# A change to a kernel

A Trainium2 kernel in raw Bass. Each change is traced through the code before it is run; then its result is given, and at the end why.

## The inputs

From the reference program:

~~~python
kernel_name = 'mk_hybrid_d1_jaxref_r8_cb97f6'
~~~

The reference program's inputs, by name, type and shape:

~~~text
L0_attn_a_x: float32 [8, 512, 128]
L0_attn_a_wq: float32 [128, 128]
L0_attn_a_bq: float32 [128]
L0_attn_a_wk: float32 [128, 128]
L0_attn_a_bk: float32 [128]
L0_attn_a_wv: float32 [128, 128]
L0_attn_a_bv: float32 [128]
L0_attn_a_wp: float32 [128, 128]
L0_attn_a_bp: float32 [128]
L0_attn_b_W_attn: float32 [128, 384]
L0_attn_b_b_attn: float32 [384]
L0_attn_b_W_proj: float32 [128, 128]
L0_attn_b_b_proj: float32 [128]
L0_ffn_Wq: float32 [128, 512]
L0_ffn_Wk: float32 [128, 512]
L0_ffn_Ws: float32 [128, 40]
L0_ffn_Wd: float32 [128, 40]
L0_ffn_Wv: float32 [5, 128, 64]
L0_ffn_Wo: float32 [5, 64, 128]
~~~

## The kernel

This version passes the check below. Parts that the changes do not touch are left out, as marked.

~~~python
import numpy as np
import concourse.bass as bass
from concourse import mybir
from contextlib import ExitStack
def attention_and_mixture(nc, x, wa, wp, ba, bv, bp, tab, wqk, wgv, wo, ident_in, mask_in, out):
    F32, F32R, BF = mybir.dt.float32, mybir.dt.float32r, mybir.dt.bfloat16
    ALU, ACT, AX = mybir.AluOpType, mybir.ActivationFunctionType, mybir.AxisListType
    B, T, C = x.shape
    P = 128
    NT = T // P
    ROUNDS = wa.shape[0]
    UNITS = ROUNDS * B
    LAST = UNITS + 3
    EPS = 1e-5
    HA, DA = 16, C // 16
    GA = 4
    SA = HA // GA
    SCALE_A = float(1.0 / np.sqrt(np.float32(DA)))
    SPLITS_Q = (0, 1, 0, 1, 2, 0)
    SPLITS_K = (0, 0, 1, 1, 0, 2)
    NSP = len(SPLITS_Q)
    ROWS_P1 = 96
    ROWS_P2 = ROWS_P1 + 2
    HF, DF, E = 8, 64, wo.shape[0] // 64
    GF = 2
    SF = HF // GF
    SCALE_F = float(DF) ** -0.5
    PAIRS = HF // 2
    NG = 2 * HF * E
    NX = E * DF
    ZCH = [(0, 128), (128, 256), (256, NX)]
# ... lines 32 to 40 left out
    NA_B = len(BANKS_A1)
    NF_B = GF * NT
    ctx = ExitStack()
    with ctx:
        def sb(name, shape, dt=F32):
            return ctx.enter_context(nc.sbuf_tensor(name, shape, dt))
        def pb(name, dt=F32):
            return ctx.enter_context(nc.psum_tensor(name, [P, 512], dt))
        class Signal:
            def __init__(self, name, per, unit=1, times=UNITS):
                self.sem = ctx.enter_context(nc.semaphore(name))
                self.per, self.unit, self.times = per, unit, times
                self.first = per * unit
            def at(self, j, n, lag=0):
                value = j * self.first + ((1 - lag) * self.per + n) * self.unit
                return min(max(value, 0), (self.times + 1) * self.first)
        ident = sb("ident", [P, P])
# ... lines 58 to 64 left out
        tab_s = sb("tab_s", [P, 2, T])
        xl = sb("xl", [P, NT, C])
        xr = sb("xr", [P, NT, C])
        xn = sb("xn", [P, NT, C])
        xnT = sb("xnT", [C, T])
# ... lines 70 to 74 left out
        parts = sb("parts", [P, 2, 3, T], BF)
        Qs = sb("Qs", [ROWS_P2, HA, T], BF)
        Ks = sb("Ks", [ROWS_P2, HA, T], BF)
        Vs = sb("Vs", [P, NT, HA, DA + 1])
        nmaxA = sb("nmaxA", [P, HA, NT])
        nmb = sb("nmb", [P, 2, GA, NT], BF)
        mrowA = sb("mrowA", [2 * GA * NT, P], BF)
        PT = sb("PT", [P, 2, NA_B, 512])
# ... lines 83 to 86 left out
        res = sb("res", [P, NT, C])
        wqk_s = sb("wqk_s", [P, 2 * HF * DF])
        wgv_s = sb("wgv_s", [P, NG + NX])
        wo_s = sb("wo_s", [P, 3, C])
        Qf = sb("Qf", [P, PAIRS, T])
        Kf = sb("Kf", [P, PAIRS, T])
        Pq = sb("Pq", [P, 2, GF * NT, T])
        gate = sb("gate", [P, E, NT, 2 * HF])
        xv = sb("xv", [P, NT, NX])
        beaten_by = sb("beaten_by", [P, E, NT, 2 * HF], BF)
        wv_s = sb("wv_s", [P, E, NT, HF])
# ... lines 98 to 106 left out
        Z = sb("Z", [P, NT, E, DF])
        ztmp = sb("ztmp", [P, 2, NT, E, DF])
        maskf = ztmp[:, 0, 0, 0:2, :].rearrange("p a b -> p (a b)")
        VBUF = 4
        vtmp = ztmp[:, :, :, :, :].rearrange("p b t e d -> p (b t e d)")[:, 0:VBUF * HF * DF].rearrange(
            "p (j h d) -> p j h d", j=VBUF, h=HF)
        ZT = parts[:, :, :, :].rearrange("p q c t -> p (q c t)").bitcast(F32).rearrange("p (c t) -> p c t", c=3)
        S1 = [pb("S1a"), pb("S1b"), pb("S1c")]
        S2 = [pb("S2a"), pb("S2b")]
        Y = pb("Y")
# ... lines 117 to 122 left out
                   "rows0", "F k2", "F k3"]
        M1_USES = ["YT6",
                   "YT7", "ZT0", "ZT2",
                   "YT0", "A q",
                   "YT1", "A k",
                   "YT2",
                   "YT3", "A v", "A out",
                   "YT4", "F gate0", "F gate2", "F q0", "F q1",
                   "YT5", "F q2", "F q3"]
        N_BANKS = [NA_B] * SA + [NF_B] * SF
        NS = SA + SF
        STEPS = NA_B
        F_STEPS = [(6, 8), (6, 9), (7, 6), (7, 8)]
        V_STEPS = [(s, b) for s, bs in ((1, (8, 9)), (2, (1, 3, 5, 8)), (3, (0, 2, 4, 7)), (4, (0, 1, 3, 4, 5, 6, 7)),
                                        (5, (0, 1, 2)))
                   for b in bs]
        N1 = sum(N_BANKS)
        AHEAD = 2
        BEFORE2 = [sum(N_BANKS[:s]) for s in range(NS)]
        BEFORE1 = [sum(N_BANKS[i % NS] for i in range(AHEAD, AHEAD + s)) for s in range(NS)]
        m0_filled = Signal("m0_filled", len(M0_USES), times=LAST)
        m0_drained = Signal("m0_drained", len(M0_USES), times=LAST)
        m1_filled = Signal("m1_filled", len(M1_USES), times=LAST)
        m1_drained = Signal("m1_drained", len(M1_USES), times=LAST)
        s1_filled = Signal("s1_filled", N1, times=LAST)
        s1_read = Signal("s1_read", SA * NA_B, times=LAST)
        s2_filled = Signal("s2_filled", N1, times=LAST)
        exps_done = Signal("exps_done", N1, times=LAST)
        y_filled = Signal("y_filled", NS, times=LAST)
        y_copied = Signal("y_copied", NS, times=LAST)
        NSET = 6
        consts_loaded = Signal("consts_loaded", NSET, 16)
        x_copied = Signal("x_copied", B, 16)
        consts_cast = Signal("consts_cast", 2)
        dve_init = Signal("dve_init", 6)
        xlA_loaded = Signal("xlA_loaded", 1, 16)
        xrA_loaded = Signal("xrA_loaded", 3, 16)
        xrF_loaded = Signal("xrF_loaded", 1, 16)
        resA_stored = Signal("resA_stored", 1, 16)
        resF_stored = Signal("resF_stored", 1, 16)
        wa_loaded = Signal("wa_loaded", 4, 16)
        scattered = Signal("scattered", 2 * NSP, 16)
        rowsA_in = Signal("rowsA_in", 2 * SA, 16)
        maxF_ready = Signal("maxF_ready", SF * NF_B)
        expF_done = Signal("expF_done", SF * NF_B)
        resA_ready = Signal("resA_ready", 1)
        resF_ready = Signal("resF_ready", 1)
        varA_ready = Signal("varA_ready", 1)
        varF_ready = Signal("varF_ready", 1)
        rstdA_ready = Signal("rstdA_ready", 1)
        rstdF_ready = Signal("rstdF_ready", 1)
        xnA_ready = Signal("xnA_ready", 1)
        xnF_ready = Signal("xnF_ready", 1)
        rot_ready = Signal("rot_ready", 2)
        part0_ready = Signal("part0_ready", 2)
        rest1_ready = Signal("rest1_ready", 2)
        part1_ready = Signal("part1_ready", 2)
        part2_ready = Signal("part2_ready", 2)
        nmb_ready = Signal("nmb_ready", SA)
        masked = Signal("masked", SA * NA_B)
        sig_e = Signal("sig_e", 1)
        v_mult = Signal("v_mult", NT * E)
        v_acc = Signal("v_acc", NT * (E - 1))
        z_mult = Signal("z_mult", HF)
        z_acc = Signal("z_acc", HF - 1)
# ... lines 188 to 194 left out
        def bank(use):
            return M0 if use in M0_USES else M1
        def is_full(use):
            return (m0_filled if use in M0_USES else m1_filled).sem
        def is_free(use):
            return (m0_drained if use in M0_USES else m1_drained).sem
        def filled(k, use, lag=0):
            uses, signal = (M0_USES, m0_filled) if use in M0_USES else (M1_USES, m1_filled)
            return signal.sem, signal.at(k, uses.index(use) + 1, lag)
        def drained(k, use, lag=0):
            uses, signal = (M0_USES, m0_drained) if use in M0_USES else (M1_USES, m1_drained)
            return signal.sem, signal.at(k, uses.index(use) + 1, lag)
        def free_for(k, use, lag=0):
            uses, signal = (M0_USES, m0_drained) if use in M0_USES else (M1_USES, m1_drained)
            return signal.sem, signal.at(k, uses.index(use), lag)
        def s1_free(k, n):
            if n <= 0:
                return (s1_read.sem, s1_read.at(k, n, 0))
            slot = max(i for i in range(NS) if BEFORE1[i] < n)
            group, b = (slot + AHEAD) % NS, n - BEFORE1[slot]
            if group >= SA:
                return expF_done.sem, expF_done.at(k, (group - SA) * NF_B + b, 2)
            done = sum(N_BANKS[(i + AHEAD) % NS] for i in range(slot) if (i + AHEAD) % NS < SA) + b
            return s1_read.sem, s1_read.at(k, done)
        def parts_of(j):
            return dict(a=0 <= j - 1 < UNITS, f=0 <= j - 2 < UNITS, f_end=0 <= j - 3 < UNITS, a_prep=0 <= j < UNITS,
                        f_prep=0 <= j - 1 < UNITS)
        block = ctx.enter_context(nc.Block())
        @block.sync
        def _(sp):
            for s in (xlA_loaded, xrA_loaded, xrF_loaded, resA_stored, resF_stored, wa_loaded, scattered,
                      rowsA_in):
                sp.sem_inc(s.sem, s.first)
            for b in range(B):
                sp.dma_start(out[b], x[b]).then_inc(x_copied.sem, 16)
            sp.dma_start(ident[:, :], ident_in).then_inc(consts_loaded.sem, 16)
            sp.dma_start(maskf, mask_in).then_inc(consts_loaded.sem, 16)
            sp.dma_start(wqk_s[:, :], wqk).then_inc(consts_loaded.sem, 16)
            sp.dma_start(wgv_s[:, :], wgv).then_inc(consts_loaded.sem, 16)
            sp.dma_start(wo_s[:, 0:2, :], wo[0:256, :].rearrange("(c p) n -> p c n", p=P)).then_inc(consts_loaded.sem, 16)
            sp.dma_start(wo_s[0:NX - 256, 2, :], wo[256:NX, :]).then_inc(consts_loaded.sem, 16)
            sp.wait_ge(x_copied.sem, 16 * B)
            sp.wait_ge(dve_init.sem, dve_init.per)
            def stream(u):
                return out[u % B].rearrange("(t p) c -> p t c", p=P)
            def iteration(j, a, f, f_end, a_prep, f_prep):
                def rows(group):
                    sp.wait_ge(*drained(j, f"rows{group}"))
                    for i in range(2):
                        sp.dma_start(Qs[ROWS_P1 + i:ROWS_P1 + i + 1, GA * group:GA * group + GA, :],
                                     mrowA[i * GA * NT:(i + 1) * GA * NT, :]).then_inc(rowsA_in.sem, 16)
                if f_end:
                    sp.wait_ge(resA_ready.sem, resA_ready.at(j, 1, 2))
                    sp.dma_start(xr[:, :, :], stream(j - 3)).then_inc(xrF_loaded.sem, 16)
                if a:
                    rows(1)
                if a_prep:
                    sp.wait_ge(xnA_ready.sem, xnA_ready.at(j, 1, 1))
                    sp.wait_ge(resF_stored.sem, resF_stored.at(j, 1, 4))
                    sp.dma_start(xl[:, :, :], stream(j)).then_inc(xlA_loaded.sem, 16)
                    sp.wait_ge(*drained(j, "A v", 1))
                    for dst, src in ((wa_s, wa), (ba_s, ba), (bv_s, bv), (tab_s, tab)):
                        dst = dst[:, :] if len(dst.shape) == 2 else dst[:, :, :]
                        sp.dma_start(dst, src[j // B]).then_inc(wa_loaded.sem, 16)
                if a:
                    rows(2)
                if f_end:
                    sp.wait_ge(resF_ready.sem, resF_ready.at(j, 1, 3))
                    sp.dma_start(stream(j - 3), res[:, :, :]).then_inc(resF_stored.sem, 16)
                if a:
                    sp.wait_ge(resF_ready.sem, resF_ready.at(j, 1, 3))
                    sp.wait_ge(resA_ready.sem, resA_ready.at(j, 1, 2))
                    sp.dma_start(xr[:, :, :], stream(j - 1)).then_inc(xrA_loaded.sem, 16)
                    sp.dma_start(wp_s[:, :], wp[(j - 1) // B]).then_inc(xrA_loaded.sem, 16)
                    sp.dma_start(bp_s[:, :], bp[(j - 1) // B]).then_inc(xrA_loaded.sem, 16)
                    rows(3)
                if a_prep:
                    sp.wait_ge(s2_filled.sem, s2_filled.at(j, BEFORE2[SA]))
                    for qk, (dst, order) in enumerate(((Qs, SPLITS_Q), (Ks, SPLITS_K))):
                        sp.wait_ge(part2_ready.sem, part2_ready.at(j, qk + 1))
                        for r in range(NSP):
                            sp.dma_start(dst[DA * r:DA * r + DA, :, :],
                                         parts[:, qk, order[r], :]).then_inc(scattered.sem, 16)
                if a:
                    sp.wait_ge(resA_ready.sem, resA_ready.at(j, 1, 1))
                    sp.dma_start(stream(j - 1), res[:, :, :]).then_inc(resA_stored.sem, 16)
                if a_prep:
                    rows(0)
            for j in range(LAST):
                iteration(j, **parts_of(j))
            sp.wait_ge(resF_stored.sem, resF_stored.at(UNITS - 1, 1))
        @block.tensor
        def _(pe):
            for s in (m0_filled, m1_filled, s1_filled, s2_filled, y_filled):
                pe.sem_inc(s.sem, s.first)
            pe.wait_ge(consts_loaded.sem, 16 * NSET)
            pe.wait_ge(dve_init.sem, dve_init.per)
            pe.wait_ge(consts_cast.sem, consts_cast.per)
            def iteration(j, a, f, f_end, a_prep, f_prep):
                def skip(use):
                    pe.wait_ge(*free_for(j, use))
                    pe.sem_inc(is_full(use), 1)
                    pe.sem_inc(is_free(use), 1)
                def pass1(slot, b):
                    group, n = (slot + AHEAD) % NS, BEFORE1[slot] + b + 1
                    t = S1[(n - 1) % len(S1)]
                    if group >= SA and b % GF:
                        return
# ... lines 303 to 308 left out
                        return
                    if group == 0 and b == 0:
                        pe.wait_ge(scattered.sem, scattered.at(j, 2 * NSP))
                    if group == SA and b == 0:
                        pe.wait_ge(*drained(j, "F q3", 1))
                        pe.wait_ge(*drained(j, "F k3", 1))
                    pe.wait_ge(*s1_free(j, (n if group < SA else n + 1) - len(S1)))
                    if group < SA:
                        for h, qt, col in BANKS_A1[b]:
                            hh, keys = GA * group + h, (qt + 1) * P
                            nc.tensor.matmul(t[:, col:col + keys], Qs[0:ROWS_P1, hh, qt * P:keys],
                                             Ks[0:ROWS_P1, hh, 0:keys], start=True, stop=False)
                            last = nc.tensor.matmul(t[:, col + qt * P:col + keys], identb[:, :], maskb[:, :],
                                                    start=False, stop=True)
                        last.then_inc(s1_filled.sem, 1)
                    else:
                        pair, qt = group - SA, b // GF
                        for h in range(GF):
                            own = slice(DF * h, DF * h + DF)
                            nc.tensor.matmul(S1[(n - 1 + h) % len(S1)][:, :], Qf[own, pair, qt * P:qt * P + P],
                                             Kf[own, pair, :], start=True, stop=True).then_inc(s1_filled.sem, 1)
                def pass2(slot, b):
                    n = BEFORE2[slot] + b + 1
                    t = S2[(n - 1) % len(S2)]
                    if not (a if slot < SA else f):
                        if b == 0:
                            pe.wait_ge(exps_done.sem, exps_done.at(j, n - 1))
                            pe.sem_inc(s2_filled.sem, N_BANKS[slot])
                            pe.sem_inc(exps_done.sem, N_BANKS[slot])
                        return
                    if b == 0 and slot < SA:
                        pe.wait_ge(rowsA_in.sem, rowsA_in.at(j, 2 * slot + 2, 1))
                    pe.wait_ge(exps_done.sem, exps_done.at(j, n - len(S2)))
                    if slot < SA:
                        for h, kt, col in BANKS_A2[b]:
                            hh = GA * slot + h
                            last = nc.tensor.matmul(t[:, col:col + T - kt * P], Ks[0:ROWS_P2, hh, kt * P:kt * P + P],
                                                    Qs[0:ROWS_P2, hh, kt * P:T], start=True, stop=True)
                    else:
                        pe.wait_ge(expF_done.sem, expF_done.at(j, NF_B * (slot - SA) + b + 1, 2))
                        for kt in range(NT):
                            last = nc.tensor.transpose(t[:, kt * P:kt * P + P], Pq[:, slot % 2, b, kt * P:kt * P + P],
                                                       ident[:, :])
                    last.then_inc(s2_filled.sem, 1)
                def has_values(slot):
                    return f_end if slot == 0 else a if slot <= SA else f
                def values(slot, kt):
                    group = (slot - 1) % NS
                    if not has_values(slot):
                        if kt == 0:
                            pe.wait_ge(y_copied.sem, y_copied.at(j, slot))
                            pe.sem_inc(y_filled.sem, 1)
                            pe.sem_inc(y_copied.sem, 1)
                        return
                    if kt == 0:
                        pe.wait_ge(y_copied.sem, y_copied.at(j, slot))
                    if group < SA:
                        through = max(b for b in range(NA_B) if any(t <= kt for _, t, _ in BANKS_A2[b]))
                        pe.wait_ge(masked.sem, masked.at(j, NA_B * group + through + 1, 1))
                        if kt == 0:
                            if group == 0:
# ... lines 370 to 384 left out
                    if kt == NT - 1:
                        last.then_inc(y_filled.sem, 1)
                def rows(group):
                    use = f"rows{group}"
                    if not (a_prep if group == 0 else a):
                        return skip(use)
                    pe.wait_ge(*free_for(j, use))
                    t = bank(use)
                    pe.wait_ge(nmb_ready.sem, nmb_ready.at(j, group + 1, 1 if group else 0))
                    nc.tensor.transpose(t[:, :].bitcast(BF)[0:2 * GA * NT, 0:P],
                                        nmb[:, :, :, :].rearrange("p j h t -> p (j h t)"),
                                        identb[:, :]).then_inc(is_full(use), 1)
                def value_transposes(slot):
                    use = f"YT{(slot - 2) % NS}"
                    if not (f_end if slot < 2 else a if slot < 2 + SA else f):
                        return skip(use)
                    pe.wait_ge(y_copied.sem, y_copied.at(j, slot))
                    pe.wait_ge(*free_for(j, use))
                    t = bank(use)
                    for i in range(NT):
                        last = nc.tensor.transpose(t[:, i * P:(i + 1) * P], ySB[:, i * P:(i + 1) * P], ident[:, :])
                    last.then_inc(is_full(use), 1)
# ... lines 407 to 428 left out
                def a_project_values():
                    if not a_prep:
                        return skip("A v")
                    pe.wait_ge(*free_for(j, "A v"))
                    t = bank("A v")
                    for i in range(NT):
                        last = nc.tensor.matmul(t[:, i * C:(i + 1) * C], xnT[:, i * P:(i + 1) * P], wa_s[:, 4, :],
                                                start=True, stop=True)
                    last.then_inc(is_full("A v"), 1)
                def a_y_transposes():
                    if not a:
                        return skip("A yNT")
                    pe.wait_ge(*drained(j, f"YT{SA - 1}"))
                    pe.wait_ge(*free_for(j, "A yNT"))
                    t = bank("A yNT")
                    for i in range(NT):
                        last = nc.tensor.transpose(t[:, i * P:(i + 1) * P], yN[:, i, :], ident[:, :])
                    last.then_inc(is_full("A yNT"), 1)
                def a_output():
                    if not a:
                        return skip("A out")
                    pe.wait_ge(xrA_loaded.sem, xrA_loaded.at(j, 3, 1))
                    pe.wait_ge(*drained(j, "A yNT"))
                    pe.wait_ge(*free_for(j, "A out"))
                    t = bank("A out")
                    for i in range(NT):
                        last = nc.tensor.matmul(t[:, i * C:(i + 1) * C], yT[:, i * P:(i + 1) * P], wp_s[:, :],
                                                start=True, stop=True)
                    last.then_inc(is_full("A out"), 1)
                def f_project(p):
                    for i, use in enumerate((f"F q{p}", f"F k{p}")):
                        if not f_prep:
                            skip(use)
                            continue
                        pe.wait_ge(*free_for(j, use))
                        t = bank(use)
                        w0 = i * HF * DF + p * P
                        nc.tensor.matmul(t[:, :], wqk_s[:, w0:w0 + P], xnT[:, :], start=True,
                                         stop=True).then_inc(is_full(use), 1)
                def f_gates(i):
                    use = f"F gate{i}"
                    if not f_prep:
                        return skip(use)
                    pe.wait_ge(*free_for(j, use))
                    if i == 0:
                        pe.wait_ge(*drained(j, "F xnT"))
                    t = bank(use)
                    nc.tensor.matmul(t[:, 0:NG + NX], xnT[:, i * P:(i + 1) * P], wgv_s[:, :],
                                     start=True, stop=True).then_inc(is_full(use), 1)
                def z_transposes(c):
                    use = f"ZT{c}"
                    if not f_end:
                        return skip(use)
                    if c == 0:
                        pe.wait_ge(z_acc.sem, z_acc.at(j, HF - 1, 3))
                    lo, hi = ZCH[c]
                    pe.wait_ge(*free_for(j, use))
                    t = bank(use)
                    for i in range(NT):
                        zi = Z[:, i, :, :].rearrange("p e d -> p (e d)")
                        last = nc.tensor.transpose(t[0:hi - lo, i * P:(i + 1) * P], zi[:, lo:hi], ident[:, :])
                    last.then_inc(is_full(use), 1)
                def f_output():
                    if not f_end:
                        return skip("F out")
                    pe.wait_ge(*drained(j, "ZT2"))
                    pe.wait_ge(*drained(j, "ZT1"))
                    pe.wait_ge(*free_for(j, "F out"))
                    t = bank("F out")
                    for i in range(NT):
                        for c, (lo, hi) in enumerate(ZCH):
                            last = nc.tensor.matmul(t[:, i * C:(i + 1) * C], ZT[0:hi - lo, c, i * P:(i + 1) * P],
                                                    wo_s[0:hi - lo, c, :], start=(c == 0), stop=(c == 2))
                    last.then_inc(is_full("F out"), 1)
                for slot in range(NS):
                    for b in range(STEPS):
# ... lines 505 to 530 left out
                        if b == 3 and (slot + 1) % NS < SA:
                            rows((slot + 1) % NS)
                        if at == (6, 5):
                            f_gates(0)
# ... lines 535 to 549 left out
        def _(act):
            for s in (exps_done, expF_done, y_copied, part0_ready, part1_ready, sig_e):
                act.sem_inc(s.sem, s.first)
            act.wait_ge(consts_loaded.sem, 16 * NSET)
            nc.scalar.activation(identb[:, :], ident[:, :], ACT.Copy).then_inc(consts_cast.sem, 1)
            nc.scalar.activation(maskb[:, :], maskf, ACT.Copy).then_inc(consts_cast.sem, 1)
            def iteration(j, a, f, f_end, a_prep, f_prep):
                def drain(use, dst, src):
                    act.wait_ge(*filled(j, use))
                    nc.scalar.activation(dst, src, ACT.Copy).then_inc(is_free(use), 1)
# ... lines 560 to 573 left out
                def exps_f(slot, b):
                    g, n = slot + AHEAD - SA, BEFORE1[slot] + b + 1
                    qt, h = divmod(b, GF)
                    act.wait_ge(maxF_ready.sem, maxF_ready.at(j, NF_B * g + b + 1, 2))
                    if g == 0 and b == 0:
                        act.wait_ge(mix_chain.sem, mix_chain.at(j, 1, 3))
                    nc.scalar.activation(Pq[:, g % 2, b, :], S1[(n - 1) % len(S1)][:, :], ACT.Exp,
                                         bias=nmaxF[:, GF * g + h, qt:qt + 1],
                                         accum_out=denF[:, qt, GF * g + h:GF * g + h + 1]).then_inc(expF_done.sem, 1)
                def rows(group):
                    if not (a_prep if group == 0 else a):
                        return
                    act.wait_ge(rowsA_in.sem, rowsA_in.at(j, 2 * group, 1 if group else 0))
                    drain(f"rows{group}", mrowA[:, :], bank(f"rows{group}")[:, :].bitcast(BF)[0:2 * GA * NT, 0:P])
                def part0(qk):
                    act.wait_ge(rot_ready.sem, rot_ready.at(j, qk + 1))
                    if qk == 0:
                        act.wait_ge(scattered.sem, scattered.at(j, 0))
                    nc.scalar.activation(parts[:, qk, 0, :], rot, ACT.Copy).then_inc(part0_ready.sem, 1)
                def part1(qk):
                    act.wait_ge(rest1_ready.sem, rest1_ready.at(j, qk + 1))
                    nc.scalar.activation(parts[:, qk, 1, :], rot2, ACT.Copy).then_inc(part1_ready.sem, 1)
                def f_copies(p):
                    act.wait_ge(expF_done.sem, expF_done.at(j, NF_B * (p + 1), 2))
                    act.wait_ge(*filled(j, f"F q{p}"))
                    nc.scalar.activation(Qf[:, p, :], bank(f"F q{p}")[:, :], ACT.Copy,
                                         scale=SCALE_F).then_inc(is_free(f"F q{p}"), 1)
                    drain(f"F k{p}", Kf[:, p, :], bank(f"F k{p}")[:, :])
                def f_gates(i):
                    use = f"F gate{i}"
                    if i == 0:
                        act.wait_ge(v_mult.sem, v_mult.at(j, v_mult.per, 2))
                    act.wait_ge(*filled(j, use))
                    nc.scalar.activation(gate[:, :, i, :], bank(use)[:, 0:NG].rearrange("p (e g) -> p e g", e=E), ACT.Copy)
                    nc.scalar.activation(xv[:, i, :], bank(use)[:, NG:NG + NX], ACT.Copy).then_inc(is_free(use), 1)
                for slot in range(NS):
                    for b in range(STEPS):
# ... lines 611 to 620 left out
                        if b == 3 and (slot + 1) % NS < SA:
                            rows((slot + 1) % NS)
                        if at == (2, 5) and a_prep:
                            act.wait_ge(*filled(j, "A v", 1))
# ... lines 625 to 631 left out
                            act.wait_ge(*filled(j, "A v"))
                            drain("F xnT", xnT[:, :], bank("F xnT")[:, :])
                        if at in F_STEPS and f_prep:
                            f_copies(F_STEPS.index(at))
                        if at == (6, 5) and f_prep:
                            f_gates(0)
                            f_gates(1)
                        if at == (6, 6) and f_prep:
                            f_gates(2)
                            f_gates(3)
                        if at == (1, 9) and f_end:
                            for c in range(3):
                                lo, hi = ZCH[c]
                                if c == 0:
                                    act.wait_ge(scattered.sem, scattered.at(j, 0))
                                drain(f"ZT{c}", ZT[0:hi - lo, c, :], bank(f"ZT{c}")[0:hi - lo, :])
                        if at == (6, 7) and f_prep:
                            act.wait_ge(*drained(j, "F gate2"))
                            act.wait_ge(*drained(j, "F gate3"))
                            nc.scalar.activation(wv_s[:, :, :, :].rearrange("p e t h -> p (e t) h"),
                                                 gate[:, :, :, 0:HF].rearrange("p e t h -> p (e t) h"),
                                                 ACT.Exp, scale=-1.0).then_inc(sig_e.sem, 1)
            for j in range(LAST):
                iteration(j, **parts_of(j))
        @block.vector
        def _(dve):
            for s in (m0_drained, m1_drained, s1_read, maxF_ready, resA_ready, resF_ready, varA_ready, varF_ready, xnA_ready,
                      xnF_ready, rot_ready, nmb_ready, v_mult, z_mult, lnA_chain, lnF_chain, maxA_chain,
                      normA_chain, pick_chain, mix_chain):
                dve.sem_inc(s.sem, s.first)
            nc.vector.memset(Qs[:, :, :], 0.0).then_inc(dve_init.sem, 1)
            nc.vector.memset(Ks[:, :, :], 0.0).then_inc(dve_init.sem, 1)
            nc.vector.memset(Y[:, :], 0.0).then_inc(dve_init.sem, 1)
            nc.vector.memset(Vs[:, :, :, :], 1.0).then_inc(dve_init.sem, 1)
            nc.vector.memset(minus_half[:, :], -0.5).then_inc(dve_init.sem, 1)
            dve.wait_ge(dve_init.sem, 5)
            nc.vector.memset(Ks[ROWS_P1:ROWS_P2, :, :], 1.0).then_inc(dve_init.sem, 1)
            dve.wait_ge(dve_init.sem, dve_init.per)
            def iteration(j, a, f, f_end, a_prep, f_prep):
                def variances(src, chain, var_ready, lag):
                    for i in range(NT):
                        last = nc.vector.bn_stats(stats[:, i, :], src[:, i, :])
                    last.then_inc(chain.sem, 1)
                    dve.wait_ge(chain.sem, chain.at(j, 1, lag))
                    for i in range(NT):
                        last = nc.vector.bn_aggr(mv[:, i, :], stats[:, i, :])
                    last.then_inc(chain.sem, 1)
                    dve.wait_ge(chain.sem, chain.at(j, 2, lag))
                    nc.vector.tensor_scalar(var_eps[:, :], mv[:, :, 1], EPS, None, ALU.add).then_inc(var_ready.sem, 1)
                def normalise(src, rstd_ready, xn_ready, lag):
                    dve.wait_ge(rstd_ready.sem, rstd_ready.at(j, 1, lag))
                    for i in range(NT):
                        last = nc.vector.tensor_scalar(xn[:, i, :], src[:, i, :], mv[:, i, 0:1], rstd[:, i:i + 1],
                                                       ALU.subtract, ALU.mult)
                    last.then_inc(xn_ready.sem, 1)
                def rotate(qk, half):
                    use = (("A q", "A qp"), ("A k", "A kp"))[qk][half]
                    if qk == 0 and half == 0:
                        dve.wait_ge(wa_loaded.sem, wa_loaded.at(j, 4))
                    if qk and half == 0:
                        dve.wait_ge(part2_ready.sem, part2_ready.at(j, 1))
                    dve.wait_ge(*filled(j, use))
                    nc.vector.scalar_tensor_tensor((rot, rot2)[half], bank(use)[:, :],
                                                   ba_s[:, 2 * qk + half:2 * qk + half + 1], tab_s[:, half, :],
                                                   ALU.add, ALU.mult).then_inc(is_free(use), 1)
                    if half:
                        for use in (("A q", "A qp"), ("A k", "A kp"))[qk]:
                            dve.wait_ge(*drained(j, use))
                        nc.vector.tensor_tensor(rot, rot, rot2, ALU.add).then_inc(rot_ready.sem, 1)
                def a_values():
                    dve.wait_ge(y_filled.sem, y_filled.at(j, SA + 1))
                    dve.wait_ge(*filled(j, "A v"))
                    nc.vector.tensor_tensor(
                        Vs[:, :, :, 0:DA], bank("A v")[:, :].rearrange("p (t h d) -> p t h d", t=NT, h=HA),
                        bv_s[:, :].rearrange("p (h d) -> p h d", h=HA).unsqueeze(1).broadcast_to([P, NT, HA, DA]),
                        ALU.add).then_inc(is_free("A v"), 1)
                def maxima(slot, b):
                    group, n = (slot + AHEAD) % NS, BEFORE1[slot] + b + 1
                    dve.wait_ge(s1_filled.sem, s1_filled.at(j, n))
                    t = S1[(n - 1) % len(S1)]
                    if group < SA:
                        segs = BANKS_A1[b]
                        h0, qt0, _ = segs[0]
                        if len(segs) == 2 and segs[1][1] == qt0:
                            last = nc.vector.tensor_reduce(nmaxA[:, GA * group + h0:GA * group + h0 + 2, qt0],
                                                           t[:, :].rearrange("p (h k) -> p h k", h=2), AX.X, ALU.max,
                                                           negate=True)
                        else:
                            for h, qt, col in segs:
                                last = nc.vector.tensor_reduce(nmaxA[:, GA * group + h, qt:qt + 1],
                                                               t[:, col:col + (qt + 1) * P], AX.X, ALU.max, negate=True)
                        last.then_inc(s1_read.sem, 1)
                    else:
                        qt, h = divmod(b, GF)
                        nc.vector.tensor_reduce(nmaxF[:, GF * (group - SA) + h, qt:qt + 1], t[:, :], AX.X, ALU.max,
                                                negate=True).then_inc(maxF_ready.sem, 1)
                def split_maxima(group, lag):
                    slot = (group - AHEAD) % NS
                    if group == 1:
                        dve.wait_ge(s1_read.sem, s1_read.at(j, SA * NA_B, 1))
                    else:
                        dve.wait_ge(s1_read.sem, s1_read.at(j, NA_B * ((group + 2) % SA + 1)))
                    before = (group - 1) % SA
                    dve.wait_ge(*filled(j, f"rows{before}", 1 if group == 1 else 0))
                    src = nmaxA[:, GA * group:GA * group + GA, :]
                    nc.vector.tensor_copy(nmb[:, 0, :, :], src).then_inc(maxA_chain.sem, 1)
                    dve.wait_ge(maxA_chain.sem, maxA_chain.at(j, group + 1, lag))
                    nc.vector.tensor_tensor(nmb[:, 1, :, :], src, nmb[:, 0, :, :], ALU.subtract).then_inc(nmb_ready.sem, 1)
                def a_norm(g):
                    dve.wait_ge(*filled(j, f"YT{g}"))
                    v = bank(f"YT{g}")[:, :].rearrange("p (t h r) -> p t h r", t=NT, h=GA)
                    nc.vector.reciprocal(recA[:, :, :], v[:, :, :, DA]).then_inc(normA_chain.sem, 1)
                    dve.wait_ge(normA_chain.sem, normA_chain.at(j, g + 1, 1))
                    nc.vector.tensor_tensor(
                        yN[:, :, GA * DA * g:GA * DA * (g + 1)].rearrange("p t (h d) -> p t h d", h=GA), v[:, :, :, 0:DA],
                        recA[:, :, :].unsqueeze(3).broadcast_to([P, NT, GA, DA]),
                        ALU.mult).then_inc(is_free(f"YT{g}"), 1)
                def a_output():
                    dve.wait_ge(outA_chain.sem, outA_chain.at(j, 1, 1))
                    dve.wait_ge(*filled(j, "A out"))
                    flat = res[:, :, :].rearrange("p t c -> p (t c)")
                    nc.vector.tensor_tensor(flat, bank("A out")[:, :], flat, ALU.add).then_inc(resA_ready.sem, 1)
                    dve.wait_ge(resA_ready.sem, resA_ready.at(j, 1, 1))
                    dve.sem_inc(is_free("A out"), 1)
# ... lines 756 to 769 left out
                def f_count(half):
                    dve.wait_ge(pick_chain.sem, pick_chain.at(j, 1, 1))
                    n = E * NT * HF
                    by = beaten_by[:, :, :, :].rearrange("p e t g -> p (e t g)")
                    beats = cmp_[:, :, :, :].rearrange("p b a g -> p (a g) b")
                    with nc.allow_low_precision(reason="counts of at most 4 are exact in bfloat16"):
                        nc.vector.tensor_reduce(by[:, n * half:n * half + n], beats[:, n * half:n * half + n, :],
                                                AX.X, ALU.add).then_inc(pick_chain.sem, 1)
# ... lines 778 to 803 left out
                def f_mix_weights():
                    dve.wait_ge(expF_done.sem, expF_done.at(j, expF_done.per, 2))
                    nc.vector.reciprocal(recF[:, :, :], denF[:, :, :]).then_inc(mix_chain.sem, 1)
                    dve.wait_ge(mix_chain.sem, mix_chain.at(j, 1, 2))
                    dve.wait_ge(pick_chain.sem, pick_chain.at(j, 3, 2))
                    nc.vector.scalar_tensor_tensor(
                        wz[:, :, :, :].rearrange("p e t h -> p e (t h)"), beaten_by[:, :, :, HF:2 * HF], 1.5,
                        recF[:, :, :].rearrange("p t h -> p (t h)").unsqueeze(1).broadcast_to([P, E, NT * HF]),
                        ALU.is_lt, ALU.mult).then_inc(mix_chain.sem, 1)
                def f_mix(g, h, lag):
                    if h == 0:
                        if g == 0:
                            dve.wait_ge(mix_chain.sem, mix_chain.at(j, 2, lag))
                        dve.wait_ge(*filled(j, f"YT{SA + g}"))
                    y = bank(f"YT{SA + g}")[:, :].rearrange("p (t h d) -> p t h d", t=NT, h=GF)
                    hh = GF * g + h
                    if hh == 1:
                        dve.wait_ge(v_acc.sem, v_acc.at(j, v_acc.per, lag))
                    if hh > 2:
                        dve.wait_ge(z_acc.sem, z_acc.at(j, hh - 2, lag))
                    nc.vector.tensor_tensor(ztmp[:, hh % 2, :, :, :] if hh else Z[:, :, :, :],
                                            y[:, :, h:h + 1, :].broadcast_to([P, NT, E, DF]),
                                            wz[:, :, :, hh].rearrange("p e t -> p t e").unsqueeze(3).broadcast_to([P, NT, E, DF]),
                                            ALU.mult).then_inc(z_mult.sem, 1)
                    if h == GF - 1:
                        dve.wait_ge(z_mult.sem, z_mult.at(j, GF * g + GF, lag))
                        dve.sem_inc(is_free(f"YT{SA + g}"), 1)
                def f_output():
                    dve.wait_ge(xrF_loaded.sem, xrF_loaded.at(j, 1, 3))
                    dve.wait_ge(resA_stored.sem, resA_stored.at(j, 1, 2))
                    dve.wait_ge(*filled(j, "F out"))
                    nc.vector.tensor_tensor(res[:, :, :].rearrange("p t c -> p (t c)"), bank("F out")[:, :],
                                            xr[:, :, :].rearrange("p t c -> p (t c)"), ALU.add).then_inc(resF_ready.sem, 1)
                    dve.wait_ge(resF_ready.sem, resF_ready.at(j, 1, 3))
                    dve.sem_inc(is_free("F out"), 1)
                for slot in range(NS):
                    nxt = (slot + 1) % NS
                    if nxt < SA and (a if nxt else a_prep):
                        split_maxima(nxt, 1 if nxt else 0)
                    for b in range(STEPS):
                        if b < N_BANKS[(slot + AHEAD) % NS] and (a if slot < 2 else f if slot < 6 else a_prep):
                            maxima(slot, b)
                        at = (slot, b)
                        if b in (1, 3) and slot in (0, 1, 6, 7) and (f if slot > 1 else f_end):
                            if (slot, b) == (6, 1):
                                f_mix_weights()
                            f_mix((slot - 2) % NS - SA, b // 2, 3 if slot < 2 else 2)
                        if at == (1, 6) and a_prep:
                            dve.wait_ge(xlA_loaded.sem, xlA_loaded.at(j, 1))
                            variances(xl, lnA_chain, varA_ready, 0)
                        if at in ((2, 6), (2, 7), (3, 5), (3, 6)) and a_prep:
                            rotate(*divmod(((2, 6), (2, 7), (3, 5), (3, 6)).index(at), 2))
                        if at == (1, 9) and a_prep:
                            normalise(xl, rstdA_ready, xnA_ready, 0)
                        if at == (5, 9) and f_prep:
                            normalise(res, rstdF_ready, xnF_ready, 1)
                        if at == (5, 3) and a_prep:
                            a_values()
                        if at == (5, 5) and a:
                            a_output()
                        if at in ((6, 7), (6, 8)) and f_prep:
                            for e in ((0, 1), (2, 3, 4))[b - 7]:
                                f_compare(e)
                        if at in ((6, 9), (7, 0)) and f_prep:
                            f_count(slot - 6)
                        if at in ((7, 1), (7, 2), (7, 9)) and f_prep:
                            f_sigmoid((1, 2, 9).index(b))
                        if at in V_STEPS and f:
                            f_value_product(*divmod(V_STEPS.index(at), E))
                        if at == (2, 1) and f_end:
                            f_output()
                        if at == (5, 7) and f_prep:
                            variances(res, lnF_chain, varF_ready, 1)
                        if b == 0 and 2 <= slot < 2 + SA and a:
                            a_norm(slot - 2)
            for j in range(LAST):
                iteration(j, **parts_of(j))
        @block.gpsimd
        def _(pool):
            for s in (rstdA_ready, rstdF_ready, outA_chain, rest1_ready, part2_ready, masked, v_acc, z_acc):
                pool.sem_inc(s.sem, s.first)
            pool.wait_ge(dve_init.sem, dve_init.per)
            def iteration(j, a, f, f_end, a_prep, f_prep):
                def mask(slot, b):
                    pool.wait_ge(exps_done.sem, exps_done.at(j, BEFORE2[slot] + b + 1))
                    tiles = PT[:, slot % 2, b, :].rearrange("p (k c) -> p k c", c=P)
                    if len(BANKS_A2[b]) == 2:
                        v, pattern = tiles[:, 0::BANKS_A2[b][1][2] // P, :], [[0, 2], [1, P]]
                    else:
                        v, pattern = tiles[:, 0, :], [[1, P]]
                    last = nc.gpsimd.affine_select(out=v, in_=v, compare_op=ALU.is_ge, fill=0.0, base=0,
                                                   pattern=pattern, channel_multiplier=-1)
                    last.then_inc(masked.sem, 1)
                def deviations(var_ready, rstd_ready, lag):
                    pool.wait_ge(var_ready.sem, var_ready.at(j, 1, lag))
                    nc.gpsimd.tensor_tensor(rstd[:, :], var_eps[:, :], minus_half[:, :], ALU.pow).then_inc(rstd_ready.sem, 1)
                def rest1(qk):
                    pool.wait_ge(part0_ready.sem, part0_ready.at(j, qk + 1))
                    nc.gpsimd.tensor_tensor(rot2, rot, parts[:, qk, 0, :], ALU.subtract).then_inc(rest1_ready.sem, 1)
                def part2(qk):
                    pool.wait_ge(part1_ready.sem, part1_ready.at(j, qk + 1))
                    nc.gpsimd.tensor_tensor(parts[:, qk, 2, :], rot2, parts[:, qk, 1, :],
                                            ALU.subtract).then_inc(part2_ready.sem, 1)
                def f_value_sum(i, e):
                    if e == 0:
                        return
                    n = i * (E - 1) + e
                    pool.wait_ge(v_mult.sem, v_mult.at(j, i * E + e + 1, 2))
                    if n > 1:
                        pool.wait_ge(v_acc.sem, v_acc.at(j, n - 1, 2))
                    nc.gpsimd.tensor_tensor(Vf[:, i, :, :], Vf[:, i, :, :], vtmp[:, n % VBUF, :, :],
                                            ALU.add).then_inc(v_acc.sem, 1)
                def f_mix(g, h, lag):
                    hh = GF * g + h
                    if hh:
                        pool.wait_ge(z_mult.sem, z_mult.at(j, hh + 1, lag))
                        if hh > 1:
                            pool.wait_ge(z_acc.sem, z_acc.at(j, hh - 1, lag))
                        nc.gpsimd.tensor_tensor(Z[:, :, :, :], Z[:, :, :, :], ztmp[:, hh % 2, :, :, :],
                                                ALU.add).then_inc(z_acc.sem, 1)
                for slot in range(NS):
                    for b in range(STEPS):
# ... lines 926 to 934 left out
                        if at == (4, 8) and a:
                            pool.wait_ge(xrA_loaded.sem, xrA_loaded.at(j, 3, 1))
                            pool.wait_ge(resF_stored.sem, resF_stored.at(j, 1, 3))
                            nc.gpsimd.tensor_tensor(res[:, :, :], xr[:, :, :],
                                                    bp_s[:, :].unsqueeze(1).broadcast_to([P, NT, C]),
                                                    ALU.add).then_inc(outA_chain.sem, 1)
# ... lines 941 to 948 left out
def kernel(L0_attn_a_x, L0_attn_a_wq, L0_attn_a_bq, L0_attn_a_wk, L0_attn_a_bk, L0_attn_a_wv, L0_attn_a_bv, L0_attn_a_wp,
# ... lines 950 to 954 left out
    B, T, C = x.shape
    H, D = 16, C // 16
    plain = [h * D + d for d in range(D) for h in range(H)]
    swapped = [h * D + (d + D // 2) % D for d in range(D) for h in range(H)]
    def layout(wq, wk, wv, wp, bq, bk, bv, bp):
        w = np.stack([wq[:, plain], wq[:, swapped], wk[:, plain], wk[:, swapped], wv], 1)
        b = np.stack([bq[plain], bq[swapped], bk[plain], bk[swapped]], 1)
        return w, wp, b, np.broadcast_to(bv, (C, C)), np.broadcast_to(bp, (C, C))
# ... lines 963 to 977 left out
    E, _, DH = Wv.shape
    HE = L0_ffn_Ws.shape[1]
    gates = np.concatenate([np.asarray(w).reshape(C, HE // E, E) for w in (L0_ffn_Ws, L0_ffn_Wd)], 1)
    arrays = {
# ... lines 982 to 987 left out
        "tab": np.stack(tabs).astype(np.float32),
        "wqk": np.concatenate([np.asarray(L0_ffn_Wq), np.asarray(L0_ffn_Wk)], 1),
        "wgv": np.concatenate([gates.transpose(0, 2, 1).reshape(C, 2 * HE), Wv.transpose(1, 0, 2).reshape(C, E * DH)], 1),
        "wo": Wo.reshape(E * DH, C),
        "ident": np.eye(128, dtype=np.float32),
        "mask": np.triu(np.full((128, 128), -1e30, np.float32), 1),
# ... lines 994 to 996 left out
    args = [nc.dram_tensor(f"in_{n}", v.shape, mybir.dt.from_np(v.dtype), kind="ExternalInput").ap()
            for n, v in arrays.items()]
    args.append(nc.dram_tensor("out_x", (B, T, C), mybir.dt.float32, kind="ExternalOutput").ap())
# ... lines 1000 to 1003 left out
~~~

## The check

Each version is built for the chip and then run in the instruction-level simulator with its race detector on. The run must end, and the outputs must be finite and agree with the reference within bounds. A version can fail by a data race, a semaphore race, a deadlock, NaN or inf, wrong values, a read of memory that it has not written, or a refusal by the build. The simulator fills memory that was never written with NaN and refuses most reads of bytes that still belong to an earlier tile. The race detector takes semaphore waits and drains, with what follows from them, as order. Queue order serves between TensorE's matmuls and transposes, except in the row-tile case below; on another engine it does not order a compute instruction's write after an earlier compute instruction's read, whatever the distance. It also counts as data races, when nothing orders them, two engines on one PSUM bank and 32-partition quadrant, reads included; two matmuls from different row tiles of one tiling mode into one bank and quadrant; and two Pool instructions in which different Q7 cores both read or both write the same 16 partitions, the cores being counted from each operand's start partition. A wait on an engine's compute instruction covers its earlier compute instructions. Most reads of SBUF or PSUM bytes last written under another tensor's name are refused, padding included.

## Change 1, to the kernel above

~~~diff
--- before.py
+++ after.py
@@ -150,11 +150,13 @@
         exps_done = Signal("exps_done", N1, times=LAST)
         y_filled = Signal("y_filled", NS, times=LAST)
         y_copied = Signal("y_copied", NS, times=LAST)
-        NSET = 6
+        NSET = 2
         consts_loaded = Signal("consts_loaded", NSET, 16)
-        x_copied = Signal("x_copied", B, 16)
+        weights_loaded = Signal("weights_loaded", 4, 16)
+        ones_ready = Signal("ones_ready", 1)
+        rows_zeroed = Signal("rows_zeroed", 2)
         consts_cast = Signal("consts_cast", 2)
-        dve_init = Signal("dve_init", 6)
+        dve_init = Signal("dve_init", 3)
         xlA_loaded = Signal("xlA_loaded", 1, 16)
         xrA_loaded = Signal("xrA_loaded", 3, 16)
         xrF_loaded = Signal("xrF_loaded", 1, 16)
@@ -225,18 +227,12 @@
             for s in (xlA_loaded, xrA_loaded, xrF_loaded, resA_stored, resF_stored, wa_loaded, scattered,
                       rowsA_in):
                 sp.sem_inc(s.sem, s.first)
-            for b in range(B):
-                sp.dma_start(out[b], x[b]).then_inc(x_copied.sem, 16)
             sp.dma_start(ident[:, :], ident_in).then_inc(consts_loaded.sem, 16)
             sp.dma_start(maskf, mask_in).then_inc(consts_loaded.sem, 16)
-            sp.dma_start(wqk_s[:, :], wqk).then_inc(consts_loaded.sem, 16)
-            sp.dma_start(wgv_s[:, :], wgv).then_inc(consts_loaded.sem, 16)
-            sp.dma_start(wo_s[:, 0:2, :], wo[0:256, :].rearrange("(c p) n -> p c n", p=P)).then_inc(consts_loaded.sem, 16)
-            sp.dma_start(wo_s[0:NX - 256, 2, :], wo[256:NX, :]).then_inc(consts_loaded.sem, 16)
-            sp.wait_ge(x_copied.sem, 16 * B)
-            sp.wait_ge(dve_init.sem, dve_init.per)
             def stream(u):
                 return out[u % B].rearrange("(t p) c -> p t c", p=P)
+            def stream_in(u):
+                return (x if u < B else out)[u % B].rearrange("(t p) c -> p t c", p=P)
             def iteration(j, a, f, f_end, a_prep, f_prep):
                 def rows(group):
                     sp.wait_ge(*drained(j, f"rows{group}"))
@@ -251,11 +247,16 @@
                 if a_prep:
                     sp.wait_ge(xnA_ready.sem, xnA_ready.at(j, 1, 1))
                     sp.wait_ge(resF_stored.sem, resF_stored.at(j, 1, 4))
-                    sp.dma_start(xl[:, :, :], stream(j)).then_inc(xlA_loaded.sem, 16)
+                    sp.dma_start(xl[:, :, :], stream_in(j)).then_inc(xlA_loaded.sem, 16)
                     sp.wait_ge(*drained(j, "A v", 1))
                     for dst, src in ((wa_s, wa), (ba_s, ba), (bv_s, bv), (tab_s, tab)):
                         dst = dst[:, :] if len(dst.shape) == 2 else dst[:, :, :]
                         sp.dma_start(dst, src[j // B]).then_inc(wa_loaded.sem, 16)
+                if j == 0:
+                    sp.dma_start(wqk_s[:, :], wqk).then_inc(weights_loaded.sem, 16)
+                    sp.dma_start(wgv_s[:, :], wgv).then_inc(weights_loaded.sem, 16)
+                    sp.dma_start(wo_s[:, 0:2, :], wo[0:256, :].rearrange("(c p) n -> p c n", p=P)).then_inc(weights_loaded.sem, 16)
+                    sp.dma_start(wo_s[0:NX - 256, 2, :], wo[256:NX, :]).then_inc(weights_loaded.sem, 16)
                 if a:
                     rows(2)
                 if f_end:
@@ -264,11 +265,13 @@
                 if a:
                     sp.wait_ge(resF_ready.sem, resF_ready.at(j, 1, 3))
                     sp.wait_ge(resA_ready.sem, resA_ready.at(j, 1, 2))
-                    sp.dma_start(xr[:, :, :], stream(j - 1)).then_inc(xrA_loaded.sem, 16)
+                    sp.dma_start(xr[:, :, :], stream_in(j - 1)).then_inc(xrA_loaded.sem, 16)
                     sp.dma_start(wp_s[:, :], wp[(j - 1) // B]).then_inc(xrA_loaded.sem, 16)
                     sp.dma_start(bp_s[:, :], bp[(j - 1) // B]).then_inc(xrA_loaded.sem, 16)
                     rows(3)
                 if a_prep:
+                    if j == 0:
+                        sp.wait_ge(rows_zeroed.sem, rows_zeroed.per)
                     sp.wait_ge(s2_filled.sem, s2_filled.at(j, BEFORE2[SA]))
                     for qk, (dst, order) in enumerate(((Qs, SPLITS_Q), (Ks, SPLITS_K))):
                         sp.wait_ge(part2_ready.sem, part2_ready.at(j, qk + 1))
@@ -336,6 +339,8 @@
                             pe.sem_inc(s2_filled.sem, N_BANKS[slot])
                             pe.sem_inc(exps_done.sem, N_BANKS[slot])
                         return
+                    if b == 0 and slot == 0:
+                        pe.wait_ge(ones_ready.sem, 1)
                     if b == 0 and slot < SA:
                         pe.wait_ge(rowsA_in.sem, rowsA_in.at(j, 2 * slot + 2, 1))
                     pe.wait_ge(exps_done.sem, exps_done.at(j, n - len(S2)))
@@ -471,6 +476,7 @@
                         return skip(use)
                     pe.wait_ge(*free_for(j, use))
                     if i == 0:
+                        pe.wait_ge(weights_loaded.sem, 16 * weights_loaded.per)
                         pe.wait_ge(*drained(j, "F xnT"))
                     t = bank(use)
                     nc.tensor.matmul(t[:, 0:NG + NX], xnT[:, i * P:(i + 1) * P], wgv_s[:, :],
@@ -659,13 +665,9 @@
                       xnF_ready, rot_ready, nmb_ready, v_mult, z_mult, lnA_chain, lnF_chain, maxA_chain,
                       normA_chain, pick_chain, mix_chain):
                 dve.sem_inc(s.sem, s.first)
-            nc.vector.memset(Qs[:, :, :], 0.0).then_inc(dve_init.sem, 1)
-            nc.vector.memset(Ks[:, :, :], 0.0).then_inc(dve_init.sem, 1)
             nc.vector.memset(Y[:, :], 0.0).then_inc(dve_init.sem, 1)
             nc.vector.memset(Vs[:, :, :, :], 1.0).then_inc(dve_init.sem, 1)
             nc.vector.memset(minus_half[:, :], -0.5).then_inc(dve_init.sem, 1)
-            dve.wait_ge(dve_init.sem, 5)
-            nc.vector.memset(Ks[ROWS_P1:ROWS_P2, :, :], 1.0).then_inc(dve_init.sem, 1)
             dve.wait_ge(dve_init.sem, dve_init.per)
             def iteration(j, a, f, f_end, a_prep, f_prep):
                 def variances(src, chain, var_ready, lag):
@@ -840,6 +842,8 @@
                     nxt = (slot + 1) % NS
                     if nxt < SA and (a if nxt else a_prep):
                         split_maxima(nxt, 1 if nxt else 0)
+                    if j == 0 and slot == SA:
+                        nc.vector.memset(Ks[ROWS_P1:ROWS_P2, :, :], 1.0).then_inc(ones_ready.sem, 1)
                     for b in range(STEPS):
                         if b < N_BANKS[(slot + AHEAD) % NS] and (a if slot < 2 else f if slot < 6 else a_prep):
                             maxima(slot, b)
@@ -882,6 +886,8 @@
         def _(pool):
             for s in (rstdA_ready, rstdF_ready, outA_chain, rest1_ready, part2_ready, masked, v_acc, z_acc):
                 pool.sem_inc(s.sem, s.first)
+            for rows in (Qs, Ks):
+                nc.gpsimd.memset(rows[0:ROWS_P1, :, :], 0.0).then_inc(rows_zeroed.sem, 1)
             pool.wait_ge(dve_init.sem, dve_init.per)
             def iteration(j, a, f, f_end, a_prep, f_prep):
                 def mask(slot, b):
~~~

### Trace

1. Hunks, in order.
 - Signals: `NSET` 6→2, `x_copied` removed, `weights_loaded` (4×16), `ones_ready` (1) and `rows_zeroed` (2) added, `dve_init` 6→3.
 - SP prologue: the `out[b] <- x[b]` copies, four weight DMAs and the waits on `x_copied` and `dve_init` are removed. `stream_in` is added.
 - SP iteration: `xl` is loaded from `stream_in(j)`, and the four weight DMAs are issued at j=0.
 - SP iteration: `xr` for attention is loaded from `stream_in(j - 1)`, and `rows_zeroed` is awaited before the j=0 scatter.
 - PE `pass2`: wait on `ones_ready`.
 - PE `f_gates(0)`: wait on `weights_loaded`.
 - DVE: memsets of `Qs`, `Ks` and the ones rows leave the prologue. The ones memset appears at j=0, slot 4.
 - Pool: memsets of `Qs[0:96]` and `Ks[0:96]`.

2. Constant counts. `consts_loaded` now receives only the ident and mask DMAs, 2×16=32. ACT and PE both wait `16 * NSET` = 32, so all increments are needed. Two DMAs in flight share the semaphore, but the wait is on their full sum, so partial completions cannot meet it. `dve_init` gets Y, Vs and `minus_half`, 3 increments. DVE, PE and Pool wait `dve_init.per` = 3. No wait for 5 or 6 remains.

3. New semaphores and their starting values. None of the three is in a `sem_inc(s.sem, s.first)` list.
 - `rows_zeroed`: the wait is for `.per` = 2, from the two Pool memsets.
 - `ones_ready`: the wait is for 1, from one memset.
 - `weights_loaded`: the wait is for 64, from four DMAs.
 
 No `.at()` offset is used, so the absence of the initial increment matches. Repeating the same constant wait at later j is harmless, since no clear exists.

4. Does removing SP's wait on `dve_init` expose a write? The remaining DVE prologue memsets touch Y (PSUM), `Vs` and `minus_half`. SP's DMAs write `xl`, `xr`, `wa_s`, `ba_s`, `bv_s`, `tab_s`, `wp_s`, `bp_s`, weights, `Qs` and `Ks`. There is no overlap with those three.
 
 SP's waits at j=0: `xnA_ready.at(0,1,1)` = 0+0+1 = 1, met by DVE's initial increment. `resF_stored.at(0,1,4)` = (-3+1)×16 = -32, clamped to 0. `drained(0, "A v", 1)` equals index+1, below `first`, and is met by DVE's initial `sem_inc`. Could PE's `skip` increment on the same drained semaphore meet it instead? A skip first waits `free_for(0, use)`, which is at least `first`, so the initial increment comes first. That closes.

5. DRAM source. For u<B the stream comes from `x`, which nothing writes, so neither `xl` at j=0..B-1 nor attention's `xr` at j=1..B needs a prior copy. At j=B, `xl` reads `out[0]`. `resF_stored.at(j,1,4)` = j-2 in units of 16. Starting from 1 and adding one per iteration from 3, value j-2 is reached by the store of iteration j-1, unit j-4. This wait is unchanged.
 
 Is `out` read before being written anywhere? The `f_end` load uses `stream(j - 3)`. At j=3 that is `out[0]`, whose attention result was stored in iteration 1 by `sp.dma_start(stream(j - 1), res...)`. Its order: at j=3 SP waits `resA_ready.at(3,1,2)` = 3, the iteration 2 result. That result's DVE add follows Pool's write of `res`, which waits `xrA_loaded.at(2,3,1)`, loads issued by SP after the iteration 1 store. The Trainium skill says that issue order on a DMA queue does not complete writes. Apart from the source of the `xr` load, these lines are the same before and after, and the removed copies contributed only an older write of `out`, now absent. No new unordered pair arises, and the values are the same because `out[u]` was formerly a plain copy of `x[u]`.

6. `Qs` and `Ks` rows 0:96. C=128, as `wqk_s` has P rows for `wqk` and `ident` is 128 square, so DA=8. The scatter writes rows 8r..8r+7 for r=0..5, rows 0..47. Rows 48..95 must come from a memset.
 
 Pool writes `rows[0:ROWS_P1, :, :]` = 0:96 of both. SP waits for 2 before the first scatter, so the write-after-write on rows 0..47 is ordered. PE's first read, `pass1` group 0, waits `scattered.at(j, 2 * NSP)`. Those DMAs were issued after SP's wait, so Pool → SP → DMA → PE orders rows 48..95 too. Group 0 is slot 6 (AHEAD=2) with `a_prep`, group 1 slot 7; groups 2 and 3 are slots 0 and 1 of j=1. Part of `pass1` is left out, but the group 0 wait is printed.

7. Is the Pool memset legal? SBUF destination, start partition 0, 96 partitions, bf16: GpSimd memset is an ordinary operation. Two Pool memsets to different tensors start at the same partition, so each 16-partition group has the same core. The loop variable `rows` shadows nothing called in the Pool block as printed.

8. `Qs` rows 96:98, formerly zeroed by the full memset. Who writes them now? `rows(group)` on SP writes `Qs[96+i, 4*group:4*group+4, :]`. Group 0 is written at the end of j=0, groups 1..3 within j=1. Readers: `pass1` stops at `ROWS_P1`. `pass2` slot s reads heads 4s..4s+3 after `rowsA_in.at(j, 2 * slot + 2, 1)`. With per=8 and unit 16, at j=1, slot 0 this is 128+2×16 = 160, the initial 128 plus the two group 0 DMAs. Slot 3 gives 128+128 = 256, all eight. Every head's rows are written before being read. DMA writes to these rows have no competing memset any more.

9. `Ks` rows 96:98. One writer: DVE at `j == 0 and slot == SA`, start partition 96, two partitions, as the removed memset had. `pass2` at j=0 returns before its wait because `a` is false. At j=1, slot 0, b=0 PE waits `ones_ready` ≥1, and later slots follow it on PE. The scatter and Pool memset touch 0:96 only, so no order with the ones memset is needed. Can this cycle? The DVE memset itself waits for nothing from j=1, and every DVE wait before it in j=0 is one that the iteration already had. No cycle.

10. Does Pool's longer prologue create a cycle? Its memsets wait on nothing. DVE, ACT and PE wait only for later Pool results. SP waits for `rows_zeroed` late in j=0, after issuing `xl`, `wa` and the weights. No cycle.

11. Weights. Issued once in iteration 0. First use needs `f_prep`, j≥1. `f_gates(0)` at (6,5) waits 64, after the early return for skips. Could `f_project(0)` read `wqk_s` earlier? Its call site is left out, but `M1_USES` puts "F gate0" and "F gate2" ahead of "F q0", and `free_for` for "F q0" requires both drained, so it cannot be issued before `f_gates(0)`. "F k0" follows "F q0" in the same function. Could gates 1..3 precede gate 0? Their call lines are left out, though the `drained(j, "F xnT")` guard already sits only in i=0. `wo_s` is read by `f_output` from j=3. All closed on printed lines apart from that gate order.

12. Mask alias. `maskf` lies in `ztmp`. ACT still waits for both constant DMAs, and PE still waits `consts_cast` = 2. DVE's first `vtmp` writes come at j=2, downstream of PE results. Y's memset is still covered by PE's `dve_init` wait.

13. Weighing. Counts, start values and first reads all match. The riskiest new access is PE's read of `Qs`/`Ks` rows 48..95, zeroed on Pool. It is closed by `sp.wait_ge(rows_zeroed.sem, rows_zeroed.per)` before the scatter together with PE's wait on `scattered`. Next is `Ks[96:98]`, closed by `pe.wait_ge(ones_ready.sem, 1)`. The forecast is that the version passes, with slight doubt from left-out lines.

Verdict before the run: it passes the check (chance of passing: 91 in 100).

### Result

The version passed the check.

## Why change 1 passed

A near version read memory that it had not written, or went out of bounds:

~~~text
RuntimeError: Attempt to read data for sbuf tensor Qs (id: 25) accessed memory that's partially uninitialized
~~~

From that version to this one:

~~~diff
--- before.py
+++ after.py
@@ -155,4 +155,5 @@
         weights_loaded = Signal("weights_loaded", 4, 16)
         ones_ready = Signal("ones_ready", 1)
+        rows_zeroed = Signal("rows_zeroed", 2)
         consts_cast = Signal("consts_cast", 2)
         dve_init = Signal("dve_init", 3)
@@ -270,4 +271,6 @@
                     rows(3)
                 if a_prep:
+                    if j == 0:
+                        sp.wait_ge(rows_zeroed.sem, rows_zeroed.per)
                     sp.wait_ge(s2_filled.sem, s2_filled.at(j, BEFORE2[SA]))
                     for qk, (dst, order) in enumerate(((Qs, SPLITS_Q), (Ks, SPLITS_K))):
@@ -663,5 +666,4 @@
                       normA_chain, pick_chain, mix_chain):
                 dve.sem_inc(s.sem, s.first)
-            nc.vector.memset(Qs[0:32, :, :], 0.0)
             nc.vector.memset(Y[:, :], 0.0).then_inc(dve_init.sem, 1)
             nc.vector.memset(Vs[:, :, :, :], 1.0).then_inc(dve_init.sem, 1)
@@ -885,4 +887,6 @@
             for s in (rstdA_ready, rstdF_ready, outA_chain, rest1_ready, part2_ready, masked, v_acc, z_acc):
                 pool.sem_inc(s.sem, s.first)
+            for rows in (Qs, Ks):
+                nc.gpsimd.memset(rows[0:ROWS_P1, :, :], 0.0).then_inc(rows_zeroed.sem, 1)
             pool.wait_ge(dve_init.sem, dve_init.per)
             def iteration(j, a, f, f_end, a_prep, f_prep):
~~~

The easiest place to break was rows 48 to 95 of `Qs` and `Ks`. With `DA` = 8 and `NSP` = 6, the scatter `dst[DA * r:DA * r + DA, :, :]` writes rows 0 to 47 only, yet `pass1` reads `Qs[0:ROWS_P1, ...]` and `Ks[0:ROWS_P1, ...]`, that is 0 to 95. The old full memsets are gone. What fills the gap is `nc.gpsimd.memset(rows[0:ROWS_P1, :, :], 0.0)` for both tensors. `sp.wait_ge(rows_zeroed.sem, rows_zeroed.per)`, 2 from 2 memsets, puts them before the scatter, and PE's `scattered` wait carries that order to the first matmul.

The near version had only `nc.vector.memset(Qs[0:32, :, :], 0.0)`, all inside the rows that the scatter writes anyway. Rows 48 to 95 of `Qs` had no writer, which matches "partially uninitialized" for `Qs`. The message names no instruction; the reader is likely the first `pass1` matmul. `Ks` had the same gap there.

The deciding rule is the check's: every byte that a matmul reads must have been written. Rows 96 and 97 have their own writers: the `rowsA_in` DMAs for `Qs` and the `ones_ready` memset for `Ks`. A chip run is not run.

The trace in hindsight. Step 6 decided it: rows 0 to 47 scattered, 48 to 95 from Pool, ordered through SP. Steps 8 and 9 close rows 96 and 97; the values 160 and 256 recount correctly.

The DRAM chain in step 5 rests partly on keeping the older code's order. Step 11 left open whether gates 1 to 3 could precede gate 0, since those calls are left out; the pass settles that for this check, as no race or unwritten read appeared. The pass likewise settles the DRAM order for the race detector only.

To carry over. When a full-tensor memset is narrowed or moved to another engine, compare the partitions that the later writers cover with those that each matmul reads, and follow a wait from the new memset to the first read.
